# Macaron block: ternary feed-forward, soft-clamped causal attention, ternary feed-forward

A Trainium2 kernel in raw Bass, and a series of changes to it. Each change is traced through the code, then its result is given.

The kernel runs a ternary-weight feed-forward block, causal attention with a tanh soft clamp, and a second feed-forward pass, each adding into the resident `X`. Attention walks 40 units per head pair, from query chunk 3 down to chunk 0. The tensor engine scores units `LEAD` ahead, the scalar engine does the tanh and exponential, GpSimd masks diagonals and adds some probability tiles, and the vector engine adds the rest. Projections, weight transposes, denominators and output products are "side jobs" alternating between PSUM banks 6 and 7: the tensor engine posts `side_done`, and the vector engine's `take` posts `side_taken`. A rotated loop of `UNITS` slots starts at `ROT` so that one pair's jobs overlap the next pair's first units, and counting semaphores order the engines.

## The inputs

The reference program's inputs, by name, type and shape:

~~~text
L0_attn_x: float32 [1, 2048, 128]
L0_attn_Wq: float32 [1024, 128]
L0_attn_Wk: float32 [1024, 128]
L0_attn_Wv: float32 [1024, 128]
L0_attn_Wo: float32 [128, 1024]
L0_ffn_w_up: float32 [512, 128]
L0_ffn_w_down: float32 [128, 512]
~~~

## The kernel

This version passes the check below.

~~~python
from contextlib import ExitStack
import concourse.bass as bass
from concourse import mybir
ALU = mybir.AluOpType
ACT = mybir.ActivationFunctionType
F32 = mybir.dt.float32
F32R = mybir.dt.float32r
P = 128
CH = 512
TPC = CH // P
LEAD = 4
AHEAD = 2
PBUF = 5
ROT = 14
def causal_units(chunks):
    units = []
    for c in reversed(range(chunks)):
        units += [(c, TPC * c + k, P * k) for k in range(TPC)]
        units += [(c, jt, 0) for jt in reversed(range(TPC * c))]
    return units
def bass_macaron_block(nc: bass.Bass, x, wq, wk, wv, wo, w_up, w_down, out):
    _, N, D = x.shape
    F = w_up.shape[0]
    HDH = wq.shape[0]
    DH = 64
    PAIRS = HDH // P
    TILES = N // P
    CHUNKS = N // CH
    FT = F // P
    LN_EPS, RMS_EPS = 1e-5, 1e-8
    SOFTCLAMP = 50.0
    SCALE = DH ** -0.5
    assert D == P and N % CH == 0 and HDH % P == 0 and P == 2 * DH and F % P == 0 and CHUNKS == 4
    UNITS_OF = causal_units(CHUNKS)
    UNITS = len(UNITS_OF)
    first_unit = {c: min(u for u, x_ in enumerate(UNITS_OF) if x_[0] == c) for c in range(CHUNKS)}
    last_unit = {c: max(u for u, x_ in enumerate(UNITS_OF) if x_[0] == c) for c in range(CHUNKS)}
    rank = {c: CHUNKS - 1 - c for c in range(CHUNKS)}
    diag_rank = {}
    for u, (c, jt, _) in enumerate(UNITS_OF):
        if jt >= TPC * c:
            diag_rank[u] = len(diag_rank) + 1
    DIAGS = len(diag_rank)
    POOL_SUMS = (7, 9, 12, 14, 20, 22, 24, 26, 32, 34)
    JOBS = [
        (14, "WT", 0, 1), (16, "WoT", 0, 0), (17, "K", 3, 1), (18, "den", 3, 0), (19, "V", 3, 1), (21, "out", 3, 0),
        (22, "Q", 3, 1), (24, "K", 2, 1), (26, "V", 2, 1), (30, "den", 2, 0), (31, "K", 1, 1), (33, "out", 2, 0),
        (34, "V", 1, 1), (35, "Q", 2, 1), (37, "Q", 1, 1), (38, "den", 1, 0), (40, "K", 0, 1), (42, "den", 0, 0),
        (43, "out", 1, 0), (45, "V", 0, 1), (46, "out", 0, 0), (50, "Q", 0, 1),
    ]
    FIRST_JOBS = [(-1, "xa", 3, 0), (-1, "WT", 0, 0), (-1, "xa", 2, 0), (-1, "K", 3, 0), (-1, "Q", 3, 0),
                  (-1, "K", 2, 0), (-1, "xa", 1, 0), (-1, "V", 3, 0), (-1, "K", 1, 0), (0, "xa", 0, 0),
                  (2, "V", 2, 0), (3, "K", 0, 0), (6, "V", 1, 0), (9, "Q", 2, 0), (10, "V", 0, 0), (12, "Q", 1, 0), (13, "Q", 0, 0)]
    LAST_JOBS = [(16, "WoT", 0, 0), (18, "den", 3, 0), (21, "out", 3, 0), (24, "fin", 3, 0), (30, "den", 2, 0),
                 (33, "out", 2, 0), (36, "fin", 2, 0), (38, "den", 1, 0), (UNITS, "out", 1, 0), (UNITS, "den", 0, 0),
                 (UNITS, "fin", 1, 0), (UNITS, "out", 0, 0), (UNITS, "fin", 0, 0)]
    ORDER = list(reversed(range(CHUNKS)))
    CHAIN = {"K": 1, "Q": 1, "WT": 1, "den": 3}
    NJ, NFJ = len(JOBS), len(FIRST_JOBS)
    NC = sum(CHAIN.get(j[1], 0) for j in JOBS)
    NFC = sum(CHAIN.get(j[1], 0) for j in FIRST_JOBS)
    assert NJ % 2 == 0 and len(JOBS) == len(LAST_JOBS) + 9 and JOBS == sorted(JOBS, key=lambda j: j[0])
    with ExitStack() as ctx:
        def sb(name, shape, dt=F32):
            return ctx.enter_context(nc.sbuf_tensor(name, shape, dt))
        def sem(name):
            return ctx.enter_context(nc.semaphore(name))
        psum = ctx.enter_context(nc.psum_tensor("psum", [P, 8, CH], F32))
        ident = sb("ident", [P, P])
        ones = sb("ones", [P, P])
        causal = sb("causal", [P, 2, P])
        X = sb("X", [P, TILES, D])
        w_up_nat = sb("w_up_nat", [P, FT, D])
        w_dn_nat = sb("w_dn_nat", [P, F])
        tern_neg = sb("tern_neg", [P, F])
        w_up_t = sb("w_up_t", [P, F], F32R)
        w_dn_t = sb("w_dn_t", [P, FT, D], F32R)
        abs_sum = sb("abs_sum", [P, 2])
        thr = sb("thr", [P, 4])
        stats = sb("stats", [P, TILES, 6])
        mv = sb("mv", [P, TILES, 2])
        root_in = sb("root_in", [P, 2, TILES])
        root_out = sb("root_out", [P, 2, TILES])
        small = sb("small", [P, TILES])
        scale_t = sb("scale_t", [P, TILES])
        shift_t = sb("shift_t", [P, TILES])
        xn = sb("xn", [P, 4, TPC, D])
        xaT = sb("xaT", [P, N])
        yT = sb("yT", [P, N])
        Qs = sb("Qs", [P, 2, N], F32R)
        K1 = sb("K1", [P, 2, N], F32R)
        K2 = sb("K2", [P, 2, N], F32R)
        V = sb("V", [P, TILES, P])
        clamped = sb("clamped", [P, 2, 2, CH])
        probs = sb("probs", [P, PBUF, 2, CH])
        psums = sb("psums", [P, 2, 2, CH])
        den_t = sb("den_t", [P, CH])
        den_r = sb("den_r", [P, CH // 32])
        den_b = sb("den_b", [P, CH])
        rden = sb("rden", [P, CH])
        OT = sb("OT", [P, 2, CH])
        raw_qkv = sb("raw_qkv", [P, 3, D])
        raw_o = sb("raw_o", [P, P])
        WTh = sb("WTh", [P, 2, P], F32R)
        WTl = sb("WTl", [P, 2, P], F32R)
        WvT = sb("WvT", [P, P])
        xah = sb("xah", [P, N], F32R)
        xal = sb("xal", [P, N], F32R)
        WoT = sb("WoT", [P, D])
        xh = K1[:, 0, 0:2 * CH].rearrange("p (b n) -> p b n", b=2)
        xl = K1[:, 1, 0:2 * CH].rearrange("p (b n) -> p b n", b=2)
        hh, hl = ([T[:, part, :].rearrange("p (f n) -> p f n", f=FT) for T in (Qs, K2)] for part in range(2))
        h = probs[:, 0:4, :, :].rearrange("p a b n -> p (a b) n").rearrange("p (b f) n -> p b f n", b=2)
        hsq = [clamped[:, :, :, :].rearrange("p a b n -> p (a b) n"), psums[:, :, :, :].rearrange("p a b n -> p (a b) n")]
        consts_ready = sem("consts_ready")
        x_loaded = [sem(f"x_loaded{c}") for c in range(CHUNKS)]
        ffn_w_loaded = sem("ffn_w_loaded")
        vstep = sem("vstep")
        gstep = sem("gstep")
        abs_summed = sem("abs_summed")
        thr_summed = sem("thr_summed")
        tern_ready = sem("tern_ready")
        tern_turned = sem("tern_turned")
        tern_stored = sem("tern_stored")
        root_asked = sem("root_asked")
        root_done = sem("root_done")
        xn_ready = sem("xn_ready")
        xn_turned = sem("xn_turned")
        xh_ready = sem("xh_ready")
        xl_ready = sem("xl_ready")
        up_done = sem("up_done")
        gelu_done = sem("gelu_done")
        sq_done = sem("sq_done")
        h_split = sem("h_split")
        down_done = sem("down_done")
        ss_done = sem("ss_done")
        yT_stored = sem("yT_stored")
        y_turned = sem("y_turned")
        x_updated = sem("x_updated")
        yT_cleared = sem("yT_cleared")
        scale_ready = sem("scale_ready")
        xa_ready = sem("xa_ready")
        xah_stored = sem("xah_stored")
        xaT_stored = sem("xaT_stored")
        raw_loaded = sem("raw_loaded")
        raw_o_loaded = sem("raw_o_loaded")
        side_done = sem("side_done")
        side_taken = sem("side_taken")
        vchain = sem("vchain")
        k_swapped = sem("k_swapped")
        scored = sem("scored")
        clamp_done = sem("clamp_done")
        exp_done = sem("exp_done")
        masked = sem("masked")
        summed = sem("summed")
        pv_done = sem("pv_done")
        normed = sem("normed")
        out_stored = sem("out_stored")
        x_v = x[0].rearrange("(t p) d -> p t d", p=P)
        out_v = out[0].rearrange("(t p) d -> p t d", p=P)
        wqkv_rows = [w.rearrange("(a p) d -> a p d", p=P) for w in (wq, wk, wv)]
        wo_cols = wo.rearrange("d (a f) -> a d f", f=P)
        def S(slot):
            return psum[:, 2 * slot:2 * slot + 2, :]
        def O(q):
            return psum[:, 4 + q % 2, :]
        def side(i, first=False):
            return psum[:, 6 + (i if first else i + NFJ) % 2, :]
        Y_BANK, SS_BANK = psum[:, 6, :], psum[:, 7, :]
        block = ctx.enter_context(nc.Block())
        @block.sync
        def _(sp):
            for c in range(CHUNKS):
                sp.dma_start(X[:, TPC * c:TPC * (c + 1), :], x_v[:, TPC * c:TPC * (c + 1), :]).then_inc(x_loaded[c], 16)
            def load_qkv(pair):
                for i, w in enumerate(wqkv_rows):
                    sp.dma_start(raw_qkv[:, i, :], w[pair]).then_inc(raw_loaded, 16)
            def swap_k(pair, c, taken):
                sp.wait_ge(side_taken, taken)
                sp.wait_ge(k_swapped, (pair * CHUNKS + rank[c]) * 32)
                cols = slice(CH * c, CH * (c + 1))
                sp.dma_start(K2[DH:P, :, cols].bitcast(F32), K1[0:DH, :, cols].bitcast(F32)).then_inc(k_swapped, 16)
                sp.dma_start(K2[0:DH, :, cols].bitcast(F32), K1[DH:P, :, cols].bitcast(F32)).then_inc(k_swapped, 16)
            load_qkv(0)
            sp.dma_start(raw_o[:, :], wo_cols[0]).then_inc(raw_o_loaded, 16)
            for i, (_, kind, c, _) in enumerate(FIRST_JOBS):
                if kind == "K":
                    swap_k(0, c, i + 1)
            with sp.Fori(0, PAIRS - 1) as p:
                load_qkv(p + 1)
                for i, (_, kind, c, nxt) in enumerate(JOBS):
                    if kind == "K":
                        swap_k(p + 1, c, p * NJ + NFJ + i + 1)
                    if kind == "WoT":
                        sp.wait_ge(side_taken, p * NJ + NFJ + i + 1)
                        sp.dma_start(raw_o[:, :], wo_cols[p + 1]).then_inc(raw_o_loaded, 16)
            for r, c in enumerate(ORDER):
                sp.wait_ge(x_updated, CHUNKS + 1 + r)
                sp.dma_start(out_v[:, TPC * c:TPC * (c + 1), :], X[:, TPC * c:TPC * (c + 1), :]).then_inc(out_stored, 16)
            sp.wait_ge(out_stored, 16 * CHUNKS)
        @block.tensor
        def _(pe):
            pe.wait_ge(consts_ready, 3)
            pe.wait_ge(abs_summed, 4)
            pe.matmul(SS_BANK[:, 0:2], ones[:, :], abs_sum[:, :], start=True, stop=True).then_inc(thr_summed, 1)
            pe.wait_ge(tern_ready, 2)
            for f in range(FT):
                pe.transpose(psum[:, 0, P * f:P * (f + 1)], w_up_nat[:, f, :], ident[:, :])
            for f in range(FT):
                last = pe.transpose(psum[:, 1, P * f:P * (f + 1)], w_dn_nat[:, P * f:P * (f + 1)], ident[:, :])
            last.then_inc(tern_turned, 1)
            pe.wait_ge(tern_stored, 2)
            def turn_xn(n, free):
                pe.wait_ge(xn_ready, n + 1)
                if free is not None:
                    pe.wait_ge(*free)
                for t in range(TPC):
                    last = pe.transpose(psum[:, n % 2, P * t:P * (t + 1)], xn[:, n % 2, t, :], ident[:, :])
                last.then_inc(xn_turned, 1)
            def ffn(k):
                b = CHUNKS * k
                def turn(c):
                    n = b + c
                    turn_xn(n, (xl_ready, b + c - 1) if c >= 2 else None)
                turn(0)
                for c in range(CHUNKS):
                    if c + 1 < CHUNKS:
                        turn(c + 1)
                    pe.wait_ge(xl_ready, b + c + 1)
                    pe.wait_ge(xh_ready, b + c + 1)
                    for f in range(FT):
                        if c > 0:
                            pe.wait_ge(gelu_done, FT * (b + c - 1) + f + 1)
                        bank = psum[:, 2 + f, :]
                        w = w_up_t[:, P * f:P * (f + 1)]
                        pe.matmul(bank, w, xh[:, c % 2, :], start=True, stop=False)
                        pe.matmul(bank, w, xl[:, c % 2, :], start=False, stop=True).then_inc(up_done, 1)
                    if c > 0:
                        down(b, c - 1)
                    if c > 1:
                        sum_h(b, c - 2)
                down(b, CHUNKS - 1)
                sum_h(b, CHUNKS - 2)
                sum_h(b, CHUNKS - 1)
                for r in range(CHUNKS):
                    turn_y(b, r)
            def down(b, c):
                if c > 0:
                    pe.wait_ge(yT_stored, b + c)
                for f in range(FT):
                    pe.wait_ge(h_split, FT * (b + c) + f + 1)
                    w = w_dn_t[:, f, :]
                    pe.matmul(Y_BANK, w, hh[c % 2][:, f, :], start=(f == 0), stop=False)
                    last = pe.matmul(Y_BANK, w, hl[c % 2][:, f, :], start=False, stop=(f == FT - 1))
                last.then_inc(down_done, 1)
            def sum_h(b, c):
                pe.wait_ge(gstep, 3 * (b + c + 1))
                for t in range(TPC):
                    i = TPC * c + t
                    last = pe.matmul(SS_BANK[:, i:i + 1], hsq[c % 2][:, 0, P * t:P * (t + 1)], ones[:, 0:1],
                                     start=True, stop=True)
                last.then_inc(ss_done, 1)
            def turn_y(b, r):
                c = ORDER[r]
                pe.wait_ge(yT_stored, b + c + 1)
                if r >= 2:
                    pe.wait_ge(x_updated, b + r - 1)
                turn_tokens(psum[:, r % 2, :], c).then_inc(y_turned, 1)
            def turn_tokens(bank, c):
                for t in range(TPC):
                    last = pe.transpose(bank[:, P * t:P * (t + 1)],
                                        yT[:, CH * c + P * t:CH * c + P * (t + 1)], ident[:, :])
                return last
            ffn(0)
            def job(i_in, base, entry, pair, first=False):
                _, kind, c, _ = entry
                bank = side(i_in, first)
                cols = slice(CH * c, CH * (c + 1))
                if not first:
                    pe.wait_ge(side_taken, base + i_in - 1)
                elif i_in > 1:
                    pe.wait_ge(side_taken, i_in - 1)
                if kind in "KQ":
                    w = slice("QK".index(kind), "QK".index(kind) + 1)
                    pe.matmul(bank, WTh[:, w, :], xah[:, cols], start=True, stop=False)
                    pe.matmul(bank, WTh[:, w, :], xal[:, cols], start=False, stop=False)
                    last = pe.matmul(bank, WTl[:, w, :], xah[:, cols], start=False, stop=True)
                elif kind == "V":
                    for t in range(TPC):
                        a = CH * c + P * t
                        last = pe.matmul(bank[:, P * t:P * (t + 1)], xaT[:, a:a + P], WvT[:, :],
                                         start=True, stop=True)
                elif kind == "WT":
                    pe.wait_ge(raw_loaded, (pair + 1) * 48)
                    for i in range(3):
                        last = pe.transpose(bank[:, P * i:P * (i + 1)], raw_qkv[:, i, :], ident[:, :])
                elif kind == "WoT":
                    pe.wait_ge(raw_o_loaded, (pair + 1) * 16)
                    last = pe.transpose(bank[:, 0:P], raw_o[:, :], ident[:, :])
                elif kind == "xa":
                    pe.wait_ge(xa_ready, rank[c] + 1)
                    for t in range(TPC):
                        last = pe.transpose(bank[:, P * t:P * (t + 1)], xn[:, rank[c], t, :], ident[:, :])
                elif kind == "fin":
                    out_i = next(i for i, e in enumerate(LAST_JOBS) if e[1:3] == ("out", c))
                    pe.wait_ge(side_taken, base + out_i + 1)
                    last = turn_tokens(bank, c)
                elif kind == "den":
                    pe.wait_ge(summed, pair * UNITS + last_unit[c] + 1)
                    for a in range(2):
                        last = pe.matmul(bank[DH * a:DH * (a + 1), :], ones[:, 0:DH], psums[:, rank[c] % 2, a, :],
                                         start=True, stop=True)
                elif kind == "out":
                    pe.wait_ge(normed, pair * CHUNKS + rank[c] + 1)
                    last = pe.matmul(bank, WoT[:, :], OT[:, rank[c] % 2, :], start=True, stop=True)
                last.then_inc(side_done, 1)
            def first_use(jt, c):
                return jt % TPC == (0 if jt >= TPC * c else TPC - 1)
            def score(pair, u, need=None, fresh=False):
                c, jt, off = UNITS_OF[u]
                slot = u % 2
                if not (fresh and u < 2):
                    pe.wait_ge(clamp_done, pair * UNITS + u - 1)
                if need is not None:
                    pe.wait_ge(side_taken, need)
                if c == CHUNKS - 1 and first_use(jt, c):
                    pe.wait_ge(k_swapped, (pair * CHUNKS + rank[jt // TPC] + 1) * 32)
                for a in range(2):
                    o = S(slot)[:, a, off:CH]
                    q = Qs[:, a, CH * c + off:CH * (c + 1)]
                    pe.matmul(o, K1[:, a, P * jt:P * (jt + 1)], q, start=True, stop=False)
                    last = pe.matmul(o, K2[:, a, P * jt:P * (jt + 1)], q, start=False, stop=True)
                last.then_inc(scored, 1)
            def attend(pair, u, need=None, fresh=False):
                c, jt, off = UNITS_OF[u]
                first, last_one = u == first_unit[c], u == last_unit[c]
                if u in diag_rank:
                    pe.wait_ge(masked, pair * DIAGS + diag_rank[u])
                else:
                    pe.wait_ge(exp_done, pair * UNITS + u + 1)
                if first and not fresh and rank[c] != 1:
                    pe.wait_ge(normed, pair * CHUNKS + rank[c] - 1)
                if need is not None:
                    pe.wait_ge(side_taken, need)
                for a in range(2):
                    o = O(rank[c])[DH * a:DH * (a + 1), off:CH]
                    last = pe.matmul(o, V[:, jt, DH * a:DH * (a + 1)], probs[:, u % PBUF, a, off:CH],
                                     start=first, stop=last_one)
                last.then_inc(pv_done, 1)
            def two_slots(pair, s, jobs, base):
                now = [(i, e) for i, e in enumerate(jobs) if e[0] in (s, s + 1)]
                for i, e in now:
                    if e[1] == "den":
                        job(i, base, e, pair)
                for u in (s + LEAD, s + LEAD + 1):
                    if u < UNITS:
                        score(pair, u)
                    elif jobs is not LAST_JOBS:
                        score(pair + 1, u - UNITS)
                for i, e in now:
                    if e[1] != "den":
                        job(i, base, e, pair + 1 if e[3] else pair)
                for v in (s, s + 1):
                    attend(pair + v // UNITS, v % UNITS)
            def first_two_slots(s):
                for u in (s + LEAD, s + LEAD + 1):
                    score(0, u, score_needs(u), True)
                for i, e in enumerate(FIRST_JOBS):
                    if e[0] in (s, s + 1):
                        job(i, 0, e, 0, first=True)
                for v in (s, s + 1):
                    attend(0, v, after("V", UNITS_OF[v][1] // TPC), True)
            def after(kind, c):
                return 1 + next(i for i, e in enumerate(FIRST_JOBS) if e[1:3] == (kind, c))
            def score_needs(u):
                c, jt, _ = UNITS_OF[u]
                return max(after("K", jt // TPC), after("Q", c))
            for i, e in enumerate(FIRST_JOBS):
                if e[0] < 0:
                    job(i, 0, e, 0, first=True)
            for u in range(LEAD):
                score(0, u, score_needs(u), fresh=True)
            for s in range(0, ROT, 2):
                first_two_slots(s)
            with pe.Fori(0, PAIRS - 1) as p:
                for s in range(ROT, ROT + UNITS, 2):
                    two_slots(p, s, JOBS, p * NJ + NFJ)
            for s in range(ROT, UNITS, 2):
                two_slots(PAIRS - 1, s, LAST_JOBS, (PAIRS - 1) * NJ + NFJ)
            for i, e in enumerate(LAST_JOBS):
                if e[0] >= UNITS:
                    job(i, (PAIRS - 1) * NJ + NFJ, e, PAIRS - 1)
            ffn(1)
        @block.scalar
        def _(act):
            def roots(n):
                act.wait_ge(root_asked, n + 1)
                act.activation(root_out[:, :, :], root_in[:, :, :], ACT.Sqrt).then_inc(root_done, 1)
            def high_part(b, c):
                act.wait_ge(xn_turned, b + c + 1)
                if c >= 2:
                    act.wait_ge(up_done, FT * (b + c - 1))
                act.copy(xh[:, c % 2, :], psum[:, c % 2, :]).then_inc(xh_ready, 1)
            def ffn(k):
                b = CHUNKS * k
                high_part(b, 0)
                for c in range(CHUNKS):
                    if c + 1 < CHUNKS:
                        high_part(b, c + 1)
                    for f in range(FT):
                        act.wait_ge(up_done, FT * (b + c) + f + 1)
                        if c >= 2:
                            act.wait_ge(h_split, FT * (b + c - 2) + f + 1)
                            act.wait_ge(sq_done, FT * (b + c - 2) + f + 1)
                        act.activation(h[:, c % 2, f, :], psum[:, 2 + f, :], ACT.Gelu).then_inc(gelu_done, 1)
                    if c > 0:
                        store_y(b, c - 1)
                    for f in range(FT):
                        act.wait_ge(gelu_done, FT * (b + c) + f + 1)
                        if c >= 2 and f == 0:
                            act.wait_ge(ss_done, b + c - 1)
                        o = hsq[c % 2][:, f, :]
                        act.activation(o, h[:, c % 2, f, :], ACT.Square).then_inc(sq_done, 1)
                store_y(b, CHUNKS - 1)
            def store_y(b, c):
                act.wait_ge(down_done, b + c + 1)
                act.copy(yT[:, CH * c:CH * (c + 1)], Y_BANK).then_inc(yT_stored, 1)
            act.dma_start(w_up_nat[:, :, :], w_up.rearrange("(t p) d -> p t d", p=P)).then_inc(ffn_w_loaded, 16)
            act.dma_start(w_dn_nat[:, :], w_down).then_inc(ffn_w_loaded, 16)
            roots(0)
            ffn(0)
            roots(1)
            roots(2)
            def normalise_xa(r):
                act.wait_ge(scale_ready, 1)
                for t in range(TPC):
                    i = TPC * ORDER[r] + t
                    ins = act.activation(xn[:, r, t, :], X[:, i, :], ACT.Identity, bias=shift_t[:, i:i + 1],
                                         scale=scale_t[:, i:i + 1])
                ins.then_inc(xa_ready, 1)
            def store_xa(r):
                i = next(i for i, e in enumerate(FIRST_JOBS) if e[1:3] == ("xa", ORDER[r]))
                cols = slice(CH * ORDER[r], CH * (ORDER[r] + 1))
                act.wait_ge(side_done, i + 1)
                act.copy(xah[:, cols], side(i, True)).then_inc(xah_stored, 1)
                act.copy(xaT[:, cols], side(i, True)).then_inc(xaT_stored, 1)
            normalise_xa(0)
            normalise_xa(1)
            store_xa(0)
            normalise_xa(2)
            store_xa(1)
            normalise_xa(3)
            store_xa(2)
            def clamp(pair, u, fresh=False):
                c, jt, off = UNITS_OF[u]
                act.wait_ge(scored, pair * UNITS + u + 1)
                if not (fresh and u < 2):
                    act.wait_ge(exp_done, pair * UNITS + u - 1)
                act.activation(clamped[:, u % 2, :, off:CH], S(u % 2)[:, :, off:CH], ACT.Tanh,
                               scale=SCALE / SOFTCLAMP).then_inc(clamp_done, 1)
            def exps(pair, u, fresh=False):
                c, jt, off = UNITS_OF[u]
                act.wait_ge(clamp_done, pair * UNITS + u + 1)
                if not (fresh and u < PBUF):
                    act.wait_ge(pv_done, pair * UNITS + u + 1 - PBUF)
                    act.wait_ge(summed, pair * UNITS + u + 1 - PBUF)
                act.activation(probs[:, u % PBUF, :, off:CH], clamped[:, u % 2, :, off:CH], ACT.Exp,
                               scale=SOFTCLAMP).then_inc(exp_done, 1)
            def slot(pair, s, fresh=False, last=False):
                if s + 1 < UNITS:
                    clamp(pair, s + 1, fresh)
                elif not last:
                    clamp(pair + 1, s + 1 - UNITS)
                exps(pair + s // UNITS, s % UNITS, fresh)
            clamp(0, 0, True)
            for s in range(ROT):
                slot(0, s, True)
                if s == 2:
                    store_xa(3)
            with act.Fori(0, PAIRS - 1) as p:
                for s in range(ROT, ROT + UNITS):
                    slot(p, s)
            for s in range(ROT, UNITS):
                slot(PAIRS - 1, s, last=True)
            roots(3)
            ffn(1)
            roots(4)
        @block.gpsimd
        def _(pool):
            pool.memset(ones[:, :], 1.0).then_inc(consts_ready, 1)
            pool.memset(ident[:, :], 0.0).then_inc(consts_ready, 1)
            pool.wait_ge(consts_ready, 2)
            pool.affine_select(out=ident[:, :], in_=ident[:, :], pattern=[[-1, P]], compare_op=ALU.not_equal,
                               fill=1.0, base=0, channel_multiplier=1).then_inc(consts_ready, 1)
            pool.memset(causal[:, :, :], 1.0).then_inc(consts_ready, 1)
            pool.wait_ge(consts_ready, 4)
            pool.affine_select(out=causal[:, :, :], in_=causal[:, :, :], pattern=[[0, 2], [1, P]],
                               compare_op=ALU.is_ge, fill=0.0, base=0, channel_multiplier=-1).then_inc(consts_ready, 1)
            pool.wait_ge(consts_ready, 5)
            def sum_squares(k):
                for c in range(CHUNKS):
                    n = CHUNKS * k + c
                    sq = hsq[c % 2]
                    pool.wait_ge(sq_done, FT * (n + 1))
                    pool.tensor_tensor(sq[:, 0, :], sq[:, 0, :], sq[:, 1, :], ALU.add).then_inc(gstep, 1)
                    pool.tensor_tensor(sq[:, 2, :], sq[:, 2, :], sq[:, 3, :], ALU.add).then_inc(gstep, 1)
                    pool.wait_ge(gstep, 3 * n + 2)
                    pool.tensor_tensor(sq[:, 0, :], sq[:, 0, :], sq[:, 2, :], ALU.add).then_inc(gstep, 1)
            def mask(pair, u):
                c, jt, off = UNITS_OF[u]
                pool.wait_ge(exp_done, pair * UNITS + u + 1)
                tile = probs[:, u % PBUF, :, off:off + P]
                pool.tensor_tensor(tile, tile, causal[:, :, :], ALU.mult).then_inc(masked, 1)
            def add_probs(pair, u):
                c = UNITS_OF[u][0]
                pool.wait_ge(exp_done, pair * UNITS + u + 1)
                pool.wait_ge(summed, pair * UNITS + u)
                total = psums[:, rank[c] % 2, :, :]
                pool.tensor_tensor(total, total, probs[:, u % PBUF, :, :], ALU.add).then_inc(summed, 1)
            sum_squares(0)
            def slot(pair, u):
                if u in diag_rank:
                    mask(pair, u)
                if u in POOL_SUMS:
                    add_probs(pair, u)
            for s in range(ROT):
                slot(0, s)
            with pool.Fori(0, PAIRS - 1) as p:
                for s in range(ROT, ROT + UNITS):
                    slot(p + s // UNITS, s % UNITS)
            for s in range(ROT, UNITS):
                slot(PAIRS - 1, s)
            sum_squares(1)
        @block.vector
        def _(dve):
            steps = [0]
            def step(ins):
                steps[0] += 1
                ins.then_inc(vstep, 1)
                dve.wait_ge(vstep, steps[0])
            def ternary():
                dve.wait_ge(ffn_w_loaded, 32)
                w_up_flat = w_up_nat[:, :, :].rearrange("p t d -> p (t d)")
                for i, w in enumerate((w_up_flat, w_dn_nat[:, :])):
                    dve.scalar_tensor_tensor(tern_neg[:, :], w, -1.0, w, ALU.mult, ALU.max).then_inc(abs_summed, 1)
                    dve.wait_ge(abs_summed, 2 * i + 1)
                    dve.tensor_reduce(abs_sum[:, i:i + 1], tern_neg[:, :], mybir.AxisListType.X,
                                      ALU.add).then_inc(abs_summed, 1)
                    dve.wait_ge(abs_summed, 2 * i + 2)
                dve.wait_ge(thr_summed, 1)
                dve.tensor_scalar(thr[:, 0:2], SS_BANK[:, 0:2], 0.5 / (F * D), None, ALU.mult)
                step(dve.tensor_scalar(thr[:, 2:4], SS_BANK[:, 0:2], -0.5 / (F * D), None, ALU.mult))
                for i, w in enumerate((w_up_flat, w_dn_nat[:, :])):
                    step(dve.tensor_scalar(tern_neg[:, :], w, thr[:, 2 + i:3 + i], None, ALU.is_lt))
                    dve.scalar_tensor_tensor(w, w, thr[:, i:i + 1], tern_neg[:, :], ALU.is_gt,
                                             ALU.subtract).then_inc(tern_ready, 1)
                    dve.wait_ge(tern_ready, i + 1)
                dve.wait_ge(tern_turned, 1)
                dve.tensor_copy(w_up_t[:, :], psum[:, 0, :]).then_inc(tern_stored, 1)
                dve.tensor_copy(w_dn_t[:, :, :].rearrange("p t d -> p (t d)"), psum[:, 1, :]).then_inc(tern_stored, 1)
                dve.memset(yT[:, :], 0.0).then_inc(yT_cleared, 1)
            def statistics(c):
                for t in range(TPC * c, TPC * (c + 1)):
                    ins = dve.bn_stats(stats[:, t, :], X[:, t, :])
                step(ins)
                for t in range(TPC * c, TPC * (c + 1)):
                    ins = dve.bn_aggr(mv[:, t, :], stats[:, t, :])
                step(ins)
            def norm_scale(n, with_rms):
                step(dve.tensor_scalar(root_in[:, 0, :], mv[:, :, 1], LN_EPS, None, ALU.add))
                if with_rms:
                    step(dve.reciprocal(small[:, :], root_in[:, 0, :]))
                    ins = dve.tensor_tensor(root_in[:, 1, :], small[:, :], mv[:, :, 1], ALU.mult)
                else:
                    ins = dve.tensor_copy(root_in[:, 1, :], root_in[:, 0, :])
                ins.then_inc(root_asked, 1)
                if n == 0:
                    ternary()
                dve.wait_ge(root_done, n + 1)
                if with_rms:
                    step(dve.scalar_tensor_tensor(small[:, :], root_out[:, 1, :], RMS_EPS, root_out[:, 0, :],
                                                  ALU.add, ALU.mult))
                    step(dve.reciprocal(scale_t[:, :], small[:, :]))
                else:
                    step(dve.reciprocal(scale_t[:, :], root_out[:, 0, :]))
            def normalise(n, c):
                if n >= 2:
                    dve.wait_ge(xn_turned, n - 1)
                for t in range(TPC):
                    i = TPC * c + t
                    ins = dve.tensor_scalar(xn[:, n % 2, t, :], X[:, i, :], mv[:, i, 0:1], scale_t[:, i:i + 1],
                                            ALU.subtract, ALU.mult)
                ins.then_inc(xn_ready, 1)
            def low_part(b, c):
                dve.wait_ge(xh_ready, b + c + 1)
                if c >= 2:
                    dve.wait_ge(up_done, FT * (b + c - 1))
                dve.tensor_tensor(xl[:, c % 2, :], psum[:, c % 2, :], xh[:, c % 2, :].bitcast(F32),
                                  ALU.subtract).then_inc(xl_ready, 1)
            def ffn(k, n_root):
                b = CHUNKS * k
                normalise(b, 0)
                normalise(b + 1, 1)
                low_part(b, 0)
                for c in range(CHUNKS):
                    if c + 1 < CHUNKS:
                        low_part(b, c + 1)
                    if c + 2 < CHUNKS:
                        normalise(b + c + 2, c + 2)
                    if c > 0:
                        dve.wait_ge(down_done, b + c)
                    for f in range(FT):
                        dve.wait_ge(gelu_done, FT * (b + c) + f + 1)
                        step(dve.tensor_copy(hh[c % 2][:, f, :], h[:, c % 2, f, :]))
                        dve.tensor_tensor(hl[c % 2][:, f, :], h[:, c % 2, f, :], hh[c % 2][:, f, :].bitcast(F32),
                                          ALU.subtract).then_inc(h_split, 1)
                dve.wait_ge(ss_done, b + CHUNKS)
                dve.tensor_scalar(root_in[:, 0, :], SS_BANK[:, 0:TILES], 1.0 / F, None,
                                  ALU.mult).then_inc(root_asked, 1)
                dve.wait_ge(root_done, n_root + 1)
                step(dve.tensor_scalar(small[:, :], root_out[:, 0, :], RMS_EPS, 2.0, ALU.add, ALU.mult))
                step(dve.reciprocal(scale_t[:, :], small[:, :]))
                for r, c in enumerate(ORDER):
                    dve.wait_ge(y_turned, b + r + 1)
                    for t in range(TPC):
                        i = TPC * c + t
                        ins = dve.scalar_tensor_tensor(X[:, i, :], psum[:, r % 2, P * t:P * (t + 1)],
                                                       scale_t[:, i:i + 1], X[:, i, :], ALU.mult, ALU.add)
                    ins.then_inc(x_updated, 1)
                    if k == 0:
                        dve.wait_ge(x_updated, r + 1)
                        statistics(c)
            for c in range(CHUNKS):
                dve.wait_ge(x_loaded[c], 16)
                statistics(c)
            norm_scale(0, True)
            ffn(0, 1)
            norm_scale(2, False)
            dve.wait_ge(vstep, steps[0])
            dve.scalar_tensor_tensor(shift_t[:, :], mv[:, :, 0], -1.0, scale_t[:, :], ALU.mult,
                                     ALU.mult).then_inc(scale_ready, 1)
            dve.memset(yT[:, :], 0.0).then_inc(yT_cleared, 1)
            def split(bank, c, T, chain):
                cols = slice(CH * c, CH * (c + 1))
                lo, hi = slice(0, DH), slice(DH, P)
                dve.tensor_copy(T[lo, 0, cols], bank[lo, :])
                dve.tensor_copy(T[hi, 1, cols], bank[hi, :]).then_inc(vchain, 1)
                dve.wait_ge(vchain, chain + 1)
                dve.tensor_tensor(T[hi, 0, cols], bank[lo, :], T[lo, 0, cols].bitcast(F32), ALU.subtract)
                return dve.tensor_tensor(T[lo, 1, cols], bank[hi, :], T[hi, 1, cols].bitcast(F32), ALU.subtract)
            def last_use(pair, units):
                return (pair - 1) * UNITS + units
            def take(i, base, entry, pair, chain, first=False):
                _, kind, c, _ = entry
                bank = side(i, first)
                cols = slice(CH * c, CH * (c + 1))
                dve.wait_ge(side_done, base + i + 1)
                if kind == "K":
                    if not first:
                        dve.wait_ge(scored, last_use(pair, first_unit[c] + TPC))
                    split(bank, c, K1, chain).then_inc(side_taken, 1)
                elif kind == "Q":
                    if not first:
                        dve.wait_ge(scored, last_use(pair, last_unit[c] + 1))
                    split(bank, c, Qs, chain).then_inc(side_taken, 1)
                elif kind == "V":
                    if not first:
                        dve.wait_ge(pv_done, last_use(pair, first_unit[c] + TPC))
                    dve.tensor_copy(V[:, TPC * c:TPC * (c + 1), :].rearrange("p t f -> p (t f)"),
                                    bank).then_inc(side_taken, 1)
                elif kind == "WT":
                    qk = bank[:, 0:2 * P].rearrange("p (i f) -> p i f", i=2)
                    dve.tensor_copy(WTh[:, :, :], qk).then_inc(vchain, 1)
                    dve.tensor_copy(WvT[:, :], bank[:, 2 * P:3 * P])
                    dve.wait_ge(vchain, chain + 1)
                    dve.tensor_tensor(WTl[:, :, :], qk, WTh[:, :, :].bitcast(F32), ALU.subtract).then_inc(side_taken, 1)
                elif kind == "xa":
                    dve.wait_ge(xah_stored, rank[c] + 1)
                    dve.wait_ge(xaT_stored, rank[c] + 1)
                    dve.tensor_tensor(xal[:, cols], bank, xah[:, cols].bitcast(F32), ALU.subtract).then_inc(side_taken, 1)
                elif kind == "fin":
                    x_c = X[:, TPC * c:TPC * (c + 1), :].rearrange("p t d -> p (t d)")
                    dve.tensor_tensor(x_c, bank, x_c, ALU.add).then_inc(side_taken, 1)
                    dve.wait_ge(side_taken, base + i + 1)
                    statistics(c)
                elif kind == "WoT":
                    dve.tensor_copy(WoT[:, :], bank[:, 0:P]).then_inc(side_taken, 1)
                elif kind == "den":
                    dve.transpose(den_t[:, :], bank).then_inc(side_taken, 1)
                    dve.wait_ge(side_taken, base + i + 1)
                    own = den_t[:, :].rearrange("p (b k) -> p b k", k=32)
                    dve.reciprocal(den_r[:, :], own[:, :, 0]).then_inc(vchain, 1)
                    dve.wait_ge(vchain, chain + 1)
                    dve.tensor_copy(den_b[:, :].rearrange("p (b k) -> p b k", k=32),
                                    den_r[:, :].unsqueeze(2).broadcast_to([P, CH // 32, 32])).then_inc(vchain, 1)
                    dve.wait_ge(vchain, chain + 2)
                    dve.transpose(rden[:, :], den_b[:, :]).then_inc(vchain, 1)
                    dve.wait_ge(vchain, chain + 3)
                    dve.wait_ge(pv_done, pair * UNITS + last_unit[c] + 1)
                    dve.tensor_tensor(OT[:, rank[c] % 2, :], O(rank[c]), rden[:, :], ALU.mult).then_inc(normed, 1)
                elif kind == "out":
                    dve.tensor_tensor(yT[:, cols], bank, yT[:, cols], ALU.add).then_inc(side_taken, 1)
            def add_probs(pair, u):
                c, jt, off = UNITS_OF[u]
                if u in POOL_SUMS:
                    return
                if u in diag_rank:
                    dve.wait_ge(masked, pair * DIAGS + diag_rank[u])
                else:
                    dve.wait_ge(exp_done, pair * UNITS + u + 1)
                dve.wait_ge(summed, pair * UNITS + u)
                total = psums[:, rank[c] % 2, :, off:CH]
                new = probs[:, u % PBUF, :, off:CH]
                if u == first_unit[c]:
                    dve.tensor_copy(total, new).then_inc(summed, 1)
                else:
                    dve.tensor_tensor(total, total, new, ALU.add).then_inc(summed, 1)
            def chain_before(jobs, i):
                return sum(CHAIN.get(e[1], 0) for e in jobs[:i])
            def slot(pair, s, jobs, base, chain):
                for i, e in enumerate(jobs):
                    if e[0] == s:
                        take(i, base, e, pair + 1 if e[3] else pair, chain + chain_before(jobs, i))
                u = s + AHEAD
                if u < UNITS:
                    add_probs(pair, u)
                elif jobs is not LAST_JOBS:
                    add_probs(pair + 1, u - UNITS)
            for s in range(-1, ROT):
                for i, e in enumerate(FIRST_JOBS):
                    if e[0] == s:
                        take(i, 0, e, 0, chain_before(FIRST_JOBS, i), first=True)
                if s == -1:
                    for u in range(AHEAD):
                        add_probs(0, u)
                else:
                    add_probs(0, s + AHEAD)
            with dve.Fori(0, PAIRS - 1) as p:
                for s in range(ROT, ROT + UNITS):
                    slot(p, s, JOBS, p * NJ + NFJ, p * NC + NFC)
            for s in range(ROT, UNITS + ROT):
                slot(PAIRS - 1, s, LAST_JOBS, (PAIRS - 1) * NJ + NFJ, (PAIRS - 1) * NC + NFC)
            norm_scale(3, True)
            ffn(1, 4)
_INS = ["L0_attn_x", "L0_attn_Wq", "L0_attn_Wk", "L0_attn_Wv", "L0_attn_Wo", "L0_ffn_w_up", "L0_ffn_w_down"]
def kernel(**inputs):
    import numpy as _np
    import concourse.bacc as _bacc
    from concourse import mybir as _mybir
    from concourse.bass_utils import run_bass_kernel_spmd as _run
    nc = _bacc.Bacc("TRN2", target_bir_lowering=False, num_devices=1)
    arrays, args = {}, []
    for name in _INS:
        a = _np.ascontiguousarray(inputs[name])
        arrays[f"in_{name}_dram"] = a
        args.append(nc.dram_tensor(f"in_{name}_dram", a.shape, _mybir.dt.from_np(a.dtype), kind="ExternalInput").ap())
    shape = tuple(inputs["L0_attn_x"].shape)
    args.append(nc.dram_tensor("out_0_dram", shape, _mybir.dt.float32, kind="ExternalOutput").ap())
    bass_macaron_block(nc, *args)
    r = _run(nc, [arrays], core_ids=[0])
    return r.results[0]["out_0_dram"]
~~~

## The check

Each version is built for the chip and then run in the instruction-level simulator with its race detector on. The run must end, and the outputs must be finite and agree with the reference within bounds. A version can fail by a data race (a PSUM bank conflict among them), a semaphore race, a deadlock, NaN or inf, wrong values, a read of memory that it has not written, or a refusal by the build. The simulator fills memory that was never written with NaN and refuses most reads of bytes that still belong to an earlier tile.

## Change 1, to the kernel above

~~~diff
--- before.py
+++ after.py
@@ -49,9 +49,9 @@
         (43, "out", 1, 0), (45, "V", 0, 1), (46, "out", 0, 0), (50, "Q", 0, 1),
     ]
     FIRST_JOBS = [(-1, "xa", 3, 0), (-1, "WT", 0, 0), (-1, "xa", 2, 0), (-1, "K", 3, 0), (-1, "Q", 3, 0),
-                  (-1, "K", 2, 0), (-1, "xa", 1, 0), (-1, "V", 3, 0), (-1, "K", 1, 0), (0, "xa", 0, 0),
-                  (2, "V", 2, 0), (3, "K", 0, 0), (6, "V", 1, 0), (9, "Q", 2, 0), (10, "V", 0, 0), (12, "Q", 1, 0), (13, "Q", 0, 0)]
-    LAST_JOBS = [(16, "WoT", 0, 0), (18, "den", 3, 0), (21, "out", 3, 0), (24, "fin", 3, 0), (30, "den", 2, 0),
+                  (-1, "V", 3, 0), (-1, "K", 2, 0), (1, "xa", 1, 0), (2, "V", 2, 0), (3, "K", 1, 0), (4, "xa", 0, 0),
+                  (6, "V", 1, 0), (7, "K", 0, 0), (9, "Q", 2, 0), (10, "V", 0, 0), (12, "Q", 1, 0), (13, "Q", 0, 0)]
+    LAST_JOBS = [(15, "WoT", 0, 0), (18, "den", 3, 0), (21, "out", 3, 0), (24, "fin", 3, 0), (30, "den", 2, 0),
                  (33, "out", 2, 0), (36, "fin", 2, 0), (38, "den", 1, 0), (UNITS, "out", 1, 0), (UNITS, "den", 0, 0),
                  (UNITS, "fin", 1, 0), (UNITS, "out", 0, 0), (UNITS, "fin", 0, 0)]
     ORDER = list(reversed(range(CHUNKS)))
@@ -449,8 +449,6 @@
             store_xa(0)
             normalise_xa(2)
             store_xa(1)
-            normalise_xa(3)
-            store_xa(2)
             def clamp(pair, u, fresh=False):
                 c, jt, off = UNITS_OF[u]
                 act.wait_ge(scored, pair * UNITS + u + 1)
@@ -475,7 +473,11 @@
             clamp(0, 0, True)
             for s in range(ROT):
                 slot(0, s, True)
-                if s == 2:
+                if s == 0:
+                    normalise_xa(3)
+                elif s == 2:
+                    store_xa(2)
+                elif s == 6:
                     store_xa(3)
             with act.Fori(0, PAIRS - 1) as p:
                 for s in range(ROT, ROT + UNITS):
~~~

`FIRST_JOBS` is reordered, the last pair's `WoT` job moves to slot 15, and `normalise_xa(3)`, `store_xa(2)` and `store_xa(3)` now run after slots 0, 2 and 6. Two things are to be checked: whether `store_xa` is reached without a `summed` or `pv_done` count held up behind the `xa` takes, and whether each K job's `side_taken` wait covers the `xal` chunk it reads.

`store_xa(2)` follows slot 2, and `exps` waits for neither count while `u < PBUF`. Its `side_done` 8 is job 7, behind the score of unit 5, which wants `clamp_done` 4; slot 2 clamps unit 3, the fourth. `store_xa(3)` follows slot 6, where `exps` of unit 6 wants `summed` 2 and `pv_done` 2. The vector engine adds units 0 and 1 at `s == -1`, ahead of the `xa` takes at slots 1 and 4, and `attend` of those units wants `side_taken` 6, the chunk 3 `V` take, also at -1. Job 10 stands behind the score of unit 9, which wants `clamp_done` 8; slot 6 clamps unit 7, the eighth. Unit 8's score wants `side_taken` 10, the take at slot 3. No count is held behind a take that waits for the store.

A first-phase job `i` above 1 waits for `side_taken` `i - 1`. The `K` jobs are 3, 6, 9 and 12, waiting for 2, 5, 8 and 11. The `xa` takes of chunks 3, 2, 1 and 0 are 0, 2, 7 and 10, posting 1, 3, 8 and 11 from the subtract into `xal`. Every wait covers its chunk.

Verdict: it passes the check.

Result: the version passed the check.

## Change 2, to the kernel above

~~~diff
--- before.py
+++ after.py
@@ -43,7 +43,7 @@
     DIAGS = len(diag_rank)
     POOL_SUMS = (7, 9, 12, 14, 20, 22, 24, 26, 32, 34)
     JOBS = [
-        (14, "WT", 0, 1), (16, "WoT", 0, 0), (17, "K", 3, 1), (18, "den", 3, 0), (19, "V", 3, 1), (21, "out", 3, 0),
+        (14, "WT", 0, 1), (15, "WoT", 0, 0), (16, "K", 3, 1), (18, "den", 3, 0), (19, "V", 3, 1), (21, "out", 3, 0),
         (22, "Q", 3, 1), (24, "K", 2, 1), (26, "V", 2, 1), (30, "den", 2, 0), (31, "K", 1, 1), (33, "out", 2, 0),
         (34, "V", 1, 1), (35, "Q", 2, 1), (37, "Q", 1, 1), (38, "den", 1, 0), (40, "K", 0, 1), (42, "den", 0, 0),
         (43, "out", 1, 0), (45, "V", 0, 1), (46, "out", 0, 0), (50, "Q", 0, 1),
~~~

In `JOBS`, the `WoT` job moves from slot 16 to 15 and the next pair's chunk 3 `K` job from 17 to 16. Two things are to be checked: whether the `K` job's `side_done` can be reached without sums that the vector engine issues only after that `take`, and whether the previous pair's `out` matmuls have all read `WoT` before it is rewritten.

The `K` job stays index 2 of `JOBS` and is issued in the tensor engine's step for slots 16 and 17, behind the scores of units 20 and 21. Within the pair, unit 21 wants `clamp_done` 20, so unit 19's clamp, which wants `exp_done` 18; `exps` of unit 17 wants `summed` 13 and `pv_done` 13. The take now stands at vector slot 16, before `add_probs` of unit 18. Slots through 15 have issued the vector's sums through unit 17, and GpSimd's own through unit 12 want only earlier exponentials and sums. The job's other wait, `side_taken` at `base + 1`, is the `WT` take at slot 14. Thirteen sums suffice and all are ahead.

The previous pair's last `out` is index 20 of 22 jobs, at slot 46 of the earlier trip. The new `WoT` transpose is index 1 of the next trip, later on the same queue, and its take waits for `side_done` at `base + 2`. The Trainium skill's page "TensorE: Matmul & The Clock Gate" states that matmuls start and complete in program order, so every earlier `out` has read `WoT` before the copy.

Verdict: it passes the check.

Result: the version passed the check.

## Change 3, to the kernel above

~~~diff
--- before.py
+++ after.py
@@ -363,8 +363,11 @@
                 for v in (s, s + 1):
                     attend(pair + v // UNITS, v % UNITS)
             def first_two_slots(s):
+                def after(kind, c):
+                    return 1 + next(i for i, e in enumerate(FIRST_JOBS) if e[1:3] == (kind, c))
                 for u in (s + LEAD, s + LEAD + 1):
-                    score(0, u, score_needs(u), True)
+                    k_chunk = {0: 3, TPC: 2, 2 * TPC: 1}.get(u)
+                    score(0, u, k_chunk and after("K", k_chunk), True)
                 for i, e in enumerate(FIRST_JOBS):
                     if e[0] in (s, s + 1):
                         job(i, 0, e, 0, first=True)
~~~

`first_two_slots` now takes its score `need` from a three-entry `k_chunk` map with a local `after`, in place of `score_needs(u)`. Two things are to be checked: whether `score` for units 16 and 17 is ordered after `take` has written chunk 2 of `Qs`, and whether `score` for unit 12 is ordered after chunk 0 of `K1` and `K2` is complete.

Units 16 and 17 belong to query chunk 2 and are scored in `first_two_slots(12)`. The map has keys 0, 4 and 8, so both pass `None`. Their `Qs` chunk comes from `FIRST_JOBS` index 13, whose take posts `side_taken` 14. Ahead of unit 16 on the tensor queue, job 14 waits for 13, job 13 for 12, and `attend` of units 10 and 11 for `after("V", 1)`, which is 13. Jobs 15 and 16 are issued after these scores. The wait for `clamp_done` 15 leads back to `exps` of unit 12, which wants `summed` 8, posted ahead of the vector engine's slot 9 take. Thirteen is the largest `side_taken` count observed, one short of 14. The matmul on `Qs` for unit 16 can therefore read while `split` still writes `T[lo, 0, cols]`: a data race.

Unit 12 also passes `None`, but it is chunk 3's first use of key chunk 0, so `score` waits for `k_swapped` 128. Both swap DMAs for chunk 0 start after `side_taken` 12, the take of that `K` job, and the full count includes their landing. `K1` and `K2` are complete there; the missing order is on `Qs` alone.

Verdict: it fails with a data race.

Result: the version failed with a data race.

~~~text
RaceCondition: Single-core race (core 0)
READ(Qs) without proper synchronization with prior op WRITE(Qs) which is DVE instruction #198, but this READ is only synchronized with DVE instructions through #195.
Prior Instruction I-3111 : DVE TensorCopy wait:S[side_done]>=14 out=[dt.float32r@Qs_set+1024:[[4096, 64], [1, 512]]] in=[dt.float32@psum_set+3584:[[4096, 64], [1, 512]]] 
Current Instruction I-541 :  PE Matmult wait:S[clamp_done]>=15 out=[dt.float32@psum_set:[[4096, 128], [1, 512]]] in=[dt.float32r@Qs_set+1024:[[4096, 128], [1, 512]], dt.float32r@K1_set+1024:[[4096, 128], [1, 128]]] start_tensor_calc=True stop_tensor_calc=False tile_size=(128, 128) tile_position=(0, 0) 
~~~
